# A change to a kernel

A Trainium2 kernel in Tile. Each change is traced through the code before it is run; then its result is given, and at the end why.

## The inputs

From the reference program:

~~~python
kernel_name = 'mk_decoder_postln_d1_seqx_r4_9ea57d'
~~~

The reference program's inputs, by name, type and shape:

~~~text
x: float32 [8, 256, 512]
ctx_2048: float32 [8, 256, 512]
mask_BxS2_ik0: int32 [8, 256]
L0_attn_W_Q: float32 [16, 512, 128]
L0_attn_W_K: float32 [16, 512, 128]
L0_attn_W_V: float32 [16, 512, 128]
L0_attn_W_O: float32 [16, 128, 512]
L0_attn_b_Q: float32 [16, 128]
L0_attn_b_K: float32 [16, 128]
L0_attn_b_V: float32 [16, 128]
L0_attn_b_O: float32 [512]
L0_xattn_Wq: float32 [512, 512]
L0_xattn_bq: float32 [512]
L0_xattn_Wk: float32 [512, 512]
L0_xattn_bk: float32 [512]
L0_xattn_Wv: float32 [512, 512]
L0_xattn_bv: float32 [512]
L0_xattn_Wo: float32 [512, 512]
L0_xattn_bo: float32 [512]
L0_xattn_ln_gamma: float32 [512]
L0_xattn_ln_beta: float32 [512]
L0_xattn_residual_scale: float32 []
L0_ffn_w1: float32 [2048, 512]
L0_ffn_b1: float32 [2048]
L0_ffn_gamma: float32 [2048]
L0_ffn_beta: float32 [2048]
L0_ffn_w2: float32 [512, 2048]
L0_ffn_b2: float32 [512]
~~~

## The kernel

This version passes the check below. Parts that the changes do not touch are left out, as marked.

~~~python
from bisect import insort
from contextlib import ExitStack
import math
import concourse.bass as bass
import concourse.tile as tile
from concourse import mybir
from concourse.masks import make_identity
from concourse._compat import with_exitstack
F32 = mybir.dt.float32
F32R = mybir.dt.float32r
BF16 = mybir.dt.bfloat16
F16 = mybir.dt.float16
I32 = mybir.dt.int32
AF = mybir.ActivationFunctionType
ALU = mybir.AluOpType
AX = mybir.AxisListType
B, S, D = 8, 256, 512
NH, DH = 16, 128
XH, XD = 16, 32
FF = 2048
NTOK = B * S
NT = NTOK // 128
NBP = 4
NHP = NH // 2
HP = 1024
MAGIC = 12582912.0
HALF = 1536.0
WARM = 14
MASKED = -1e30
EPS = 1e-5
E50 = math.exp(50.0)
EM50 = math.exp(-50.0)
PLAN = {
# ... lines 34 to 36 left out
    "off": {"c": {0: -8, 3: -8, 4: 26, 5: 10, 6: -12, 7: 5, 8: 5, 9: -3}, "f": {0: -6, 2: 8, 4: 7, 7: 4, 8: 8, 9: -9, 10: -12, 11: -1, 12: -14, 13:
# ... lines 38 to 44 left out
        -5}},
    "lim": {"wqraw": 1, "kvp": 2, "kvs": 4, "cr": 2, "woraw": 1, "x1T": 2, "tp": 3, "qst": 2, "qp": 4, "kx": 1, "vx": 1, "u": 2, "rr": 1, "den": 2,
        "pt": 2, "sc": 2, "av": 1, "rp": 2, "cT": 4, "d": 4, "xq": 2, "xT": 3, "xo": 1, "b1r": 1, "xx": 1, "h": 4, "hq": 3, "hT": 2, "y": 3, "up": 2,
        "dn": 3},
# ... lines 49 to 51 left out
SCHED = {
    "first": (
        "Q000 Q100 Q001 WK w00 u00 Q101 w10 u10 WV r00 R00 BA r10 Q010 Q011 w01 u01 H00 L00 Q110 R10 Q111 w11 u11 H10 L10 r01 V0 v0 V1 v1 "
        "X0 V2 v2 V3 v3 X1 R01 H01 L01 r11 R11 H11 L11 f0 f2 BW"
    ),
    "unit": (
        "Q000 s00 Q001 a00 s01 a01 w00 Q010 u00 S0 BA s10 r00 Q011 m0 o00- o01- a10 w01 d00- R00 X0 s11 r01 H00 x0 a11 "
        "o10- Q100 S1 Q101 u01 o11- w10 d01- L00 n0 m1 R01 r10 H01 BP N0 u10 R10 L01 x1 BK Q110 n1 Q111 w11 t00 d11- "
        "t01 V0 v0 BV H10 c01 k01 u11 r11 V1 v1 c00 V2 k00 N1 X1 f0 z00 G0 z01 y0 t10 t11 c10 R11 c11 V3 H11 l0 k10 k11 "
        "L10 L11 v2 z10 z11 G1 y1 d10- v3 BW f2 l1"
    ),
}
def f32(ap):
    return ap.bitcast(F32)
@with_exitstack
def decoder_kernel(ctx: ExitStack, tc: tile.TileContext, a, out):
    nc = tc.nc
    PSUM = bass.MemoryType.PSUM
    DRAM = bass.MemoryType.DRAM
    const = ctx.enter_context(tc.tile_pool(name="const", bufs=1))
    keep = ctx.enter_context(tc.tile_pool(name="keep", bufs=2))
    self_attn = ExitStack()
    sb = self_attn.enter_context(tc.tile_pool(name="sb", bufs=2))
    dram = ctx.enter_context(tc.tile_pool(name="dram", bufs=1, space=DRAM))
    pp = self_attn.enter_context(tc.tile_pool(name="pp", bufs=2, space=PSUM))
    BUFS = {"w": 5, "xt": 2, "raw": 3, "rf": 3, "rh": 3, "ve": 3, "vf": 3, "wf": 3, "sw": 3, "u": 4, "aw": 2, "e": 2, "sg": 2, "wt": 3, "z": 2,
            "bc": 3, "bv": 2, "sm": 8}
    PBUFS = {"pj": 3, "sc": 1, "wt": 2, "z": 1, "po": 1}
    mark, ends = [0], {}
    def in_order(names):
        ins = list(nc.cur_bb.bb.instructions)
        new = ins[mark[0]:]
        mark[0] = len(ins)
        for i in new:
            e = str(i.engine).split(".")[-1]
            if e in names:
                if e in ends:
                    tc.add_manual_dep(i, ends[e].name, mybir.DependencyInfo(mybir.DependencyClass.NoSync, mybir.DependencyReason.DATA), reason="order")
                ends[e] = i
    def T(tag, shape, dt=F32, name=None):
        return (keep if tag in ("w", "xt") else sb).tile(shape, dt, name=name or tag, tag=tag, bufs=BUFS.get(tag, 1))
    def PS(tag, shape):
        return pp.tile(shape, F32, name="p" + tag, tag="p" + tag, bufs=PBUFS[tag])
    ident = const.tile([128, 128], F32, name="ident")
    make_identity(nc, ident)
    ones = sb.tile([128, 128], F32, name="ones", tag="ones", bufs=1)
    nc.vector.memset(ones, 1.0)
    nhalf = const.tile([128, 1], F32, name="nhalf")
    nc.vector.memset(nhalf, -0.5)
    magic = const.tile([128, 1], F32, name="magic")
    nc.vector.memset(magic, MAGIC)
    acc = const.tile([128, NT, 512], F32, name="acc")
    half = const.tile([128, 1], F32, name="half")
    nc.vector.memset(half, HALF)
    unhalf = const.tile([128, 128], F16, name="unhalf")
    nc.vector.memset(unhalf, -HALF / 128)
    csum = const.tile([128, 512], F16, name="csum")
    wscale = const.tile([128, 4], F32, name="wscale")
    absum = sb.tile([128, 2, 8], F32, name="absum", tag="absum", bufs=1)
    a1s = const.tile([128, NT], F32, name="a1s")
    ctab = sb.tile([128, 1, 256], F32, name="ctab", tag="ctab", bufs=1)
    stab = sb.tile([128, 1, 256], F32, name="stab", tag="stab", bufs=1)
    bqk = sb.tile([128, 2, NH], F32, name="bqk", tag="bqk", bufs=1)
    bkx = const.tile([128, 4], F32, name="bkx")
    bqx = const.tile([128, 4], F32, name="bqx")
    rsc = const.tile([128, 3], F32, name="rsc")
    mki = sb.tile([128, B, 2], I32, name="mki", tag="mki", bufs=1)
    mkf = const.tile([128, B, 2], F32, name="mkf")
    xs = [dram.tile([128, 2, 4, 512], F32R, name=f"xs{i}") for i in range(NBP)]
    ks = [dram.tile([128, 4, 512], F32, name=f"ks{i}") for i in range(NBP)]
    vs = [dram.tile([128, 2, 512], F32, name=f"vs{b}") for b in range(B)]
    wq_s = [dram.tile([128, 8192], (BF16, F16)[i], name=f"wq{i}") for i in range(2)]
    def mm3(ps, lh, ll, rh, rl, first, last):
        nc.tensor.matmul(ps, lh, rh, start=first, stop=False)
        nc.tensor.matmul(ps, lh, rl, start=False, stop=False)
        nc.tensor.matmul(ps, ll, rh, start=False, stop=last)
    def raw_load(src):
        raw = T("raw", [128, 1024])
        nc.sync.dma_start(raw, src)
        return raw
    def split(hi, lo, raw, eng):
        nc.vector.tensor_copy(hi, raw)
        eng.tensor_tensor(lo, raw, f32(hi), ALU.subtract)
    def split_w(raw, tag="w"):
        w = T(tag, [128, 2, 1024], F32R)
        split(w[:, 0], w[:, 1], raw, nc.vector)
        return w
    def load_w(src):
        return split_w(raw_load(src))
    def x_raws(src):
        sf = src.rearrange("p k c -> p (k c)")
        return [raw_load(sf[:, 1024 * i : 1024 * i + 1024]) for i in range(2)]
    def x_split(t, raw, i, eng):
        tf = t.rearrange("p h k c -> p h (k c)")
        cs = slice(1024 * i, 1024 * i + 1024)
        split(tf[:, 0, cs], tf[:, 1, cs], raw, eng)
    def load_x(src, eng):
        raws = x_raws(src)
        t = T("xt", [128, 2, 4, 512], F32R)
        for i in range(2):
            x_split(t, raws[i], i, eng)
        return t
    def bcast(tag, name, n=512):
        t = T(tag, [128, n], name=name)
        nc.sync.dma_start(t, a[name].to_broadcast([128, n]))
        return t
    def wchunk(wi, c):
        return raw_load(a[f"w{wi + 1}T"][:, 1024 * c : 1024 * c + 1024])
    def wq_abs(raw, wi, c):
        nc.scalar.activation(raw, raw, AF.Abs, accum_out=absum[:, wi, c : c + 1])
    def wq_tot(wi):
        wq_t[wi] = T("sm", [128, 1], name="tot")
        nc.vector.tensor_reduce(wq_t[wi], absum[:, wi], AX.X, ALU.add)
    def wq_mean(wi):
        ps = PS("pj", [128, 512])
        nc.tensor.matmul(ps[:, 0:1], ones, wq_t[wi], start=True, stop=True)
        nc.vector.tensor_scalar(wscale[:, wi : wi + 1], ps[:, 0:1], 1.0 / (FF * D), 1e-5, ALU.mult, ALU.max)
        nc.vector.reciprocal(wscale[:, 2 + wi : 3 + wi], wscale[:, wi : wi + 1])
    def wq_round(raw, wi, c):
        nc.vector.tensor_scalar(raw, raw, wscale[:, 2 + wi : 3 + wi], 1.0, ALU.mult, ALU.min)
        nc.vector.tensor_scalar(raw, raw, -1.0, MAGIC, ALU.max, ALU.add)
        q = T("bc", [128, 1024], (BF16, F16)[wi], name="wqt")
        nc.vector.tensor_scalar(q, raw, -MAGIC, None, ALU.add)
        nc.sync.dma_start(wq_s[wi][:, 1024 * c : 1024 * c + 1024], q)
    wq_t = {}
    def setup_consts():
        nc.sync.dma_start(ctab[:, 0], a["ctab"])
        nc.sync.dma_start(stab[:, 0], a["stab"])
        nc.sync.dma_start(bqk, a["bqk"])
    def setup_late():
        nc.sync.dma_start(bkx, a["bkx"])
        nc.sync.dma_start(bqx, a["bqx"])
        nc.sync.dma_start(mki, a["maskT"])
        nc.sync.dma_start(rsc[:, 0:1], a["rs"].to_broadcast([128, 1]))
    def setup_late2():
        nc.vector.tensor_scalar(rsc[:, 0:1], rsc[:, 0:1], 0.0, 0.3, ALU.max, ALU.min)
        nc.vector.tensor_tensor(rsc[:, 1:2], rsc[:, 0:1], rsc[:, 0:1], ALU.mult)
        nc.vector.tensor_copy(mkf, mki)
        nc.vector.tensor_scalar(mkf, mkf, 0.5, E50, ALU.is_gt, ALU.mult)
        nc.vector.tensor_scalar(mkf, mkf, EM50, None, ALU.max)
    def init_acc(bp):
        ts_ = slice(4 * bp, 4 * bp + 4)
        nc.sync.dma_start(acc[:, ts_], a["xn"][:, ts_])
    hw, kv0 = {}, {}
    def load_hp(hp, n, raw=None):
        hw.setdefault(hp, {})[n] = split_w(raw_load(a[n][hp]) if raw is None else raw)
        if n == "wV":
            bvh = T("bv", [128, 256])
            nc.sync.dma_start(bvh, a["bV"][:, 256 * hp : 256 * hp + 256].to_broadcast([128, 256]))
            hw[hp]["bv"] = bvh
    def v3(t):
        return t.rearrange("p (b c) -> p b c", b=2)
    class Unit:
        def __init__(self, hp, bp):
            self.hp, self.bp = hp, bp
            self.r, self.at, self.ps, self.sw, self.u, self.v = {}, {}, {}, {}, {}, {}
        def load(self):
            self.xt = T("xt", [128, 2, 4, 512], F32R)
            nc.sync.dma_start(f32(self.xt[:]), f32(xs[self.bp][:]))
        def first(self, k, raw, wraw):
            if k == 0:
                self.xt = T("xt", [128, 2, 4, 512], F32R)
                hw.setdefault(0, {})["wQ"] = T("w", [128, 2, 1024], F32R)
            w = hw[0]["wQ"].rearrange("p h (k c) -> p h k c", k=4)[:, :, k]
            wr, xr = wraw[:, 256 * k : 256 * k + 256], raw[:, 512 * (k % 2) : 512 * (k % 2) + 512]
            nc.vector.tensor_copy(w[:, 0], wr)
            nc.scalar.copy(self.xt[:, 0, k], xr)
            nc.vector.tensor_tensor(w[:, 1], wr, f32(w[:, 0]), ALU.subtract)
            nc.vector.tensor_tensor(self.xt[:, 1, k], xr, f32(self.xt[:, 0, k]), ALU.subtract)
        def xload(self):
            self.raws = x_raws(a["xT"][self.bp])
        def xsplit(self, i):
            if i == 0:
                self.xt = T("xt", [128, 2, 4, 512], F32R)
            x_split(self.xt, self.raws[i], i, nc.vector)
        def qk(self, h, i, half):
            w = hw[self.hp]["wK" if i else "wQ"].rearrange("p h (k c) -> p h k c", k=4)
            xt = self.xt
            if half == 0:
                self.ps[h, i] = PS("pj", [128, 512])
            ps = self.ps[h, i]
            cs = slice(128 * h, 128 * h + 128)
            for k in (2 * half, 2 * half + 1):
                mm3(ps, w[:, 0, k, cs], w[:, 1, k, cs], xt[:, 0, k], xt[:, 1, k], k == 0, k == 3)
        def bias(self, h, i):
            return bqk[:, i, 2 * self.hp + h : 2 * self.hp + h + 1]
        def swap(self, h, i):
            ps, bias = self.ps[h, i], self.bias(h, i)
            sw = T("sw", [128, 512])
            self.sw[h, i] = sw
            nc.scalar.activation(sw[0:64], ps[64:128], AF.Identity, bias=bias[64:128])
            nc.scalar.activation(sw[64:128], ps[0:64], AF.Identity, bias=bias[0:64])
        def rcos(self, h, i):
            u = T("u", [128, 512])
            self.u[h, i] = u
            nc.vector.scalar_tensor_tensor(v3(u), v3(self.ps.pop((h, i))), self.bias(h, i), ctab.to_broadcast([128, 2, 256]), ALU.add, ALU.mult)
        def rsin(self, h, i):
            sw = self.sw[h, i]
            nc.gpsimd.tensor_tensor(v3(sw), v3(sw), stab.to_broadcast([128, 2, 256]), ALU.mult)
        def radd(self, h, i):
            u, sw = v3(self.u[h, i]), v3(self.sw.pop((h, i)))
            if i == 0:
                self.r[h] = T("rf", [128, 2, 256]), T("rh", [128, 1536], F32R)
                nc.gpsimd.tensor_tensor(v3(self.r[h][0][:, 0]), u[:, :, 0:128], sw[:, :, 0:128], ALU.add)
                u, sw = u[:, :, 128:256], sw[:, :, 128:256]
            nc.gpsimd.tensor_tensor(u, u, sw, ALU.add)
        def parts(self, h, i):
            c, n = ((0, 256), (512, 512))[i]
            r = self.r[h][1]
            return [v3(r[:, c + n * j : c + n * j + n]) for j in range(2)]
        def rhi(self, h, i):
            u = v3(self.u[h, i])
            nc.scalar.copy(self.parts(h, i)[0], u if i else u[:, :, 128:256])
        def rlo(self, h, i):
            u = v3(self.u.pop((h, i)))
            hi, lo = self.parts(h, i)
            if i:
                nc.vector.tensor_copy(v3(self.r[h][0][:, 1]), u[:, :, 0:128])
            (nc.gpsimd if i else nc.vector).tensor_tensor(lo, u if i else u[:, :, 128:256], f32(hi), ALU.subtract)
        def vp(self, t):
            wv = hw[self.hp]["wV"].rearrange("p h (k c) -> p h k c", k=4)
            self.ps["v", t] = PS("pj", [128, 512])
            ps = self.ps["v", t]
            ts_ = slice(128 * t, 128 * t + 128)
            for k in range(4):
                mm3(ps[:, 0:256], self.xt[:, 0, k, ts_], self.xt[:, 1, k, ts_], wv[:, 0, k], wv[:, 1, k], k == 0, k == 3)
        def vev(self, t):
            ps, bv = self.ps.pop(("v", t))[:, 0:256], hw[self.hp]["bv"]
            if t % 2:
                nc.vector.tensor_tensor(self.v[t // 2][1], ps, bv, ALU.add)
            else:
                self.v[t // 2] = T("ve", [128, 2, 256], F32R), T("vf", [128, 256])
                self.u["v", t] = T("u", [128, 256], name="vtmp")
                nc.vector.tensor_tensor(self.u["v", t], ps, bv, ALU.add)
        def vsp(self, t):
            v, vt = self.v[t // 2][0], self.u.pop(("v", t))
            nc.scalar.copy(v[:, 0], vt)
            nc.gpsimd.tensor_tensor(v[:, 1], vt, f32(v[:, 0]), ALU.subtract)
        def sc(self, b2, h):
            (qh, ql), (kh, kl) = self.parts(h, 0), self.parts(h, 1)
            q0, k0 = [v3(self.r[h][0][:, i]) for i in range(2)]
            sc = PS("sc", [128, 384])
            nc.tensor.matmul(sc[:, 0:128], q0[:, b2], k0[:, b2], start=True, stop=True)
            mm3(sc[:, 128:384], qh[:, b2], ql[:, b2], kh[:, b2], kl[:, b2], True, True)
            self.ps["s", b2, h] = sc
        def sev(self, b2, h):
            if h == 0:
                self.at[b2] = [T("aw", [128, 2, 3, 128]), T("sg", [128, 2, 3, 128], BF16)]
            aw, sg = self.at[b2]
            sc3 = self.ps.pop(("s", b2, h)).rearrange("p (a c) -> p a c", a=3)
            nc.scalar.activation(aw[:, h], sc3, AF.Abs, scale=1.0 / math.sqrt(DH))
            nc.scalar.activation(sg[:, h], sc3, AF.Sign)
        def sel(self, b2):
            aw = self.at[b2][0]
            for blk in (0, 2):
                nc.gpsimd.affine_select(aw[:, :, blk], aw[:, :, blk], pattern=[[0, 2], [-1, 128]],
                                        compare_op=ALU.is_ge, fill=MASKED, base=0, channel_multiplier=1)
        def smax(self, b2):
            aw, sg = self.at[b2]
            nm = T("sm", [128, 2, 2], name="nm")
            nc.vector.tensor_reduce(nm[:, :, 0], aw[:, :, 0], AX.X, ALU.max, negate=True)
            nc.vector.tensor_reduce(nm[:, :, 1], aw[:, :, 1:3].rearrange("p h a c -> p h (a c)"), AX.X, ALU.max, negate=True)
            self.at[b2] = [aw, sg, nm]
        def sexp(self, b2):
            aw, sg, nm = self.at[b2]
            rd = T("sm", [128, 2, 2], name="rd")
            for h in range(2):
                for i, blk in ((0, slice(0, 1)), (1, slice(1, 3))):
                    nc.scalar.activation(aw[:, h, blk], aw[:, h, blk], AF.Exp, bias=nm[:, h, i : i + 1], accum_out=rd[:, h, i : i + 1])
            self.at[b2] = [aw, sg, rd]
        def ssum(self, b2):
            rd = self.at[b2][2]
            nc.vector.tensor_scalar(rd, rd, 1e-6, None, ALU.add)
            nc.vector.reciprocal(rd, rd)
        def snorm(self, b2):
            aw, sg, rd = self.at[b2]
            e = T("e", [128, 2, 3, 128])
            for h in range(2):
                for i, blk in ((0, slice(0, 1)), (1, slice(1, 3))):
                    nc.vector.scalar_tensor_tensor(e[:, h, blk], aw[:, h, blk], rd[:, h, i : i + 1], sg[:, h, blk], ALU.mult, ALU.mult)
            self.at[b2] = [e, {}]
        def tr(self, b2, h):
            e, wt = self.at[b2]
            wps = PS("wt", [128, 3, 128])
            for i in range(3):
                nc.tensor.transpose(wps[:, i], e[:, h, i], ident)
            wt[h] = wps
        def tcp(self, b2, h):
            wt, wf = T("wt", [128, 4, 128], F32R), T("wf", [128, 128])
            d = self.at[b2][1]
            nc.scalar.copy(wt[:, 0:2], d[h][:, 0:2])
            nc.scalar.copy(wf, d[h][:, 2])
            d[h] = (d[h], wt, wf)
        def tlo(self, b2, h):
            d = self.at[b2][1]
            ps, wt, wf = d[h]
            nc.vector.tensor_tensor(wt[:, 2:4], ps[:, 0:2], f32(wt[:, 0:2]), ALU.subtract)
            d[h] = (wt, wf)
        def zv(self, b2, h):
            if h == 0:
                self.ps["z", b2] = PS("z", [128, 2, 256])
            zps = self.ps["z", b2]
            (wt, wf), (v, vf) = self.at[b2][1][h], self.v[b2]
            vh = slice(128 * h, 128 * h + 128)
            mm3(zps[:, h], v[:, 0, vh], v[:, 1, vh], wt[:, 0:2], wt[:, 2:4], True, False)
            nc.tensor.matmul(zps[:, h, 128:256], vf[:, vh], wf, start=False, stop=True)
        def zhi(self, b2):
            z = T("z", [128, 2, 2, 256], F32R)
            nc.scalar.copy(z[:, 0], self.ps["z", b2])
            self.at[b2] = [z]
        def zlo(self, b2):
            z = self.at[b2][0]
            nc.vector.tensor_tensor(z[:, 1], self.ps.pop(("z", b2)), f32(z[:, 0]), ALU.subtract)
        def op(self, b2, t):
            z = self.at[b2][0]
            wo = hw[self.hp]["wO"].rearrange("p h (k c) -> p h k c", k=2)
            ps = PS(("po", "z")[t], [128, 512])
            ts_ = slice(128 * t, 128 * t + 128)
            for h in range(2):
                mm3(ps, z[:, 0, h, ts_], z[:, 1, h, ts_], wo[:, 0, h], wo[:, 1, h], h == 0, h == 1)
            self.ps["o", b2, t] = ps
        def oacc(self, b2, t):
            tt = 4 * self.bp + 2 * b2 + t
            nc.vector.tensor_tensor(acc[:, tt], acc[:, tt], self.ps.pop(("o", b2, t)), ALU.add)
    def kpart(w, k):
        v = w[k // 2].rearrange("p h (k c) -> p h k c", k=2)
        return v[:, 0, k % 2], v[:, 1, k % 2]
    def kproj(ps, xt, wk, m):
        mc = slice(128 * m, 128 * m + 128)
        for k in range(4):
            wh, wl = kpart(wk, k)
            mm3(ps, wh[:, mc], wl[:, mc], xt[:, 0, k], xt[:, 1, k], k == 0, k == 3)
    def vproj(ps, xt, wv, t):
        ts_ = slice(128 * t, 128 * t + 128)
        for k in range(4):
            wh, wl = kpart(wv, k)
            mm3(ps, xt[:, 0, k, ts_], xt[:, 1, k, ts_], wh, wl, k == 0, k == 3)
    units = [Unit(hp, bp) for hp in range(NHP) for bp in range(NBP)]
    def run(fs):
        for f in fs:
            f()
    ATT = {"s": "sc", "a": "sev", "S": "sel", "m": "smax", "x": "sexp", "n": "ssum", "N": "snorm", "t": "tr", "c": "tcp", "k": "tlo",
           "z": "zv", "y": "zhi", "l": "zlo", "o": "op", "d": "oacc"}
    PRJ = {"w": "swap", "u": "rcos", "r": "rsin", "R": "radd", "H": "rhi", "L": "rlo", "f": "vsp", "Q": "qk", "V": "vp", "v": "vev"}
    def emit(spec, u, p, q, extra):
        for w in spec.split():
            if w[0] in PRJ:
                if u is not None:
                    getattr(u, PRJ[w[0]])(*[int(c) for c in w[1:]])
            elif w[0] in ATT:
                x = q if w[-1] == "-" else p
                if x is not None:
                    getattr(x, ATT[w[0]])(*[int(c) for c in w[1:].rstrip("-")])
            else:
                run(extra.get(w, []))
    bo = {}
    def add_bo(t):
        nc.gpsimd.tensor_tensor(acc[:, t], acc[:, t], bo["t"], ALU.add)
    A0 = 6
    def background(ui):
        u = units[ui]
        ex = {k: [] for k in ("BA", "BK", "BV", "BW", "X0", "X1", "G0", "G1", "BP", "WK", "WV")}
        if ui == 0:
            ex["WK"].append(lambda: load_hp(0, "wK", first["wK"]))
            ex["WV"].append(lambda: load_hp(0, "wV", first["wV"]))
        nx = units[ui + 1] if ui + 1 < len(units) else None
        if nx is not None and nx.hp == 0:
            ex["BA"].append(nx.xload)
            for i in range(2):
                ex[f"X{i}"].append(lambda i=i: nx.xsplit(i))
        elif nx is not None:
            ex["BA"].append(nx.load)
        if u.hp == 0:
            ex["BA" if ui else "X1"].append(lambda: init_acc(u.bp))
            ex["BA" if ui else "X1"].append(lambda: nc.sync.dma_start(f32(xs[u.bp][:]), f32(u.xt[:])))
        for n, hp, k0, k1 in ([("wO", u.hp, "BA", "BW")], [], [("wQ", u.hp + 1, "BA", "BW")],
                              [("wK", u.hp + 1, "BA", "BK"), ("wV", u.hp + 1, "BV", "BW")])[u.bp]:
            if (ui or n == "wO") and hp < NHP:
                raws = {}
                ex[k0].append(lambda n=n, hp=hp, raws=raws: raws.update(w=raw_load(a[n][hp])))
                ex[k1].append(lambda n=n, hp=hp, raws=raws: load_hp(hp, n, raws["w"]))
        for u0, per, f in ((A0, 2, wq_abs), (A0 + 10, 1, wq_round)):
            if u0 <= ui < u0 + 16 // per:
                for j in range(per):
                    i = per * (ui - u0) + j
                    rr = {}
                    ex["BA"].append(lambda i=i, rr=rr: rr.update(w=wchunk(i // 8, i % 8)))
                    ex[f"G{j}"].append(lambda i=i, rr=rr, f=f: f(rr["w"], i // 8, i % 8))
        if ui == 1:
            ex["BA"].append(lambda: bo.update(t=bcast("bc", "bO")))
        if ui == len(units) - 2:
            ex["BA"].append(lambda: kv0.update(wk0r=raw_load(a["wkx"][:, 0:1024])))
            ex["BW"].append(lambda: kv0.update(wk0=split_w(kv0["wk0r"])))
        if ui == len(units) - 1:
            ex["BA"].append(lambda: kv0.update(cr=x_raws(a["ctxT"][0]), wk1r=raw_load(a["wkx"][:, 1024:2048])))
            def ctx_split(i):
                if i == 0:
                    kv0["ctx"] = T("xt", [128, 2, 4, 512], F32R)
                x_split(kv0["ctx"], kv0["cr"][i], i, (nc.vector, nc.gpsimd)[i])
                kv0[f"wv{i}r"] = raw_load(a["wvx"][:, 1024 * i : 1024 * i + 1024])
            for i in range(2):
                ex[f"X{i}"].append(lambda i=i: ctx_split(i))
            for k, n in (("BK", "wk1"), ("BV", "wv0"), ("BW", "wv1")):
                ex[k].append(lambda n=n: kv0.update({n: split_w(kv0[n + "r"])}))
        if ui == 4:
            ex["BA"].append(setup_late)
        if ui == 5:
            ex["G0"].append(setup_late2)
        if ui in (A0 + 8, A0 + 9):
            ex["G0"] += [lambda wi=wi: (wq_tot, wq_mean)[ui - A0 - 8](wi) for wi in range(2)]
        if A0 + 2 <= ui < A0 + 18:
            ex["BP"].append(lambda: add_bo(ui - A0 - 2))
        return ex
    warm = PS("po", [128, 512])
    for i in range(WARM):
        nc.tensor.matmul(warm[:, 0:128], ones, ident, start=True, stop=True)
    nc.scalar.copy(T("sm", [128, 1]), nhalf)
    wraw, xraw = T("raw", [128, 1024]), [T("raw", [128, 1024]) for i in range(2)]
    x0 = a["xT"][0].rearrange("p k c -> p (k c)")
    for k in range(4):
        nc.sync.dma_start(wraw[:, 256 * k : 256 * k + 256], a["wQ"][0][:, 256 * k : 256 * k + 256])
        nc.sync.dma_start(xraw[k // 2][:, 512 * (k % 2) : 512 * (k % 2) + 512], x0[:, 512 * k : 512 * k + 512])
    setup_consts()
    first = {}
    for n in ("wK", "wV"):
        first[n] = T("z", [128, 1024])
        nc.sync.dma_start(first[n], a[n][0])
    for k in range(4):
        units[0].first(k, xraw[k // 2], wraw)
    for ui, u in enumerate(units):
        emit(SCHED["unit" if ui else "first"], u, units[ui - 1] if ui > 0 else None, units[ui - 2] if ui > 1 else None, background(ui))
        if ui == 0:
            in_order(["PE", "Activation", "DVE", "Pool", "SP"])
    prev, before = (units[-1], units[-2]) if units else (None, None)
    in_order(["Activation", "DVE", "Pool", "SP"])
    wk, wv, ctx0 = [kv0[f"wk{i}"] for i in range(2)], [kv0[f"wv{i}"] for i in range(2)], kv0["ctx"]
    bv0 = bcast("aw", "bvx")
    tail = ["s00 a00 o00- d00-", "s01 a01 S0 m0 o01- d01-", "s10 a10 x0 o10- d10- n0 N0", "s11 a11 S1 o11- d11-", "t00 t01 c00 c01 k00 k01 m1 x1",
            "z00 z01 y0 l0 n1 N1", "t10 t11 c10 c11 k10 k11", "z10 z11 y1 l1"]
    ctx1 = load_x(a["ctxT"][1], nc.gpsimd)
    for i in range(8):
        ps = PS("pj", [128, 512])
        st = T("rh", [128, 512], name="kv")
        if i < 4:
            kproj(ps, ctx0, wk, i)
            nc.scalar.activation(st, ps, AF.Identity, bias=bkx[:, i : i + 1])
            nc.sync.dma_start(ks[0][:, i], st)
        else:
            vproj(ps, ctx0, wv, i - 4)
            nc.vector.tensor_tensor(st, ps, bv0, ALU.add)
            nc.sync.dma_start(vs[(i - 4) // 2][:, i % 2], st)
        emit(tail[i], None, prev, before, {})
    emit("o00- d00- o01- d01- o10- d10- o11- d11-", None, None, prev, {})
    self_attn.close()
    in_order([])
    post = ctx.enter_context(tc.tile_pool(name="post", bufs=1))
    px = ctx.enter_context(tc.tile_pool(name="px", bufs=1, space=PSUM))
    CAP = {"w": 5, "xt": 2, "mv": 12, "D": 2, "B": 4, **PLAN["cap"]}
    LIM = {"sc": 2, "up": 2, "den": 1, "rr": 1, "wqraw": 1, "woraw": 1, "b1r": 1, "xT": 1, **PLAN["lim"]}
    kinds, maker, count = {}, {}, {}
    H, steps, tiles, unit, last, readers = {}, [], {}, [None], {}, {}
    class Step:
        pass
    def tile_(key, groups, shape, dt=F32):
        tiles[key] = [groups.split(), shape, dt, []]
        kinds.setdefault(key.rstrip("0123456789"), []).append(key)
    def S(opts, rd=(), wr=(), new=(), table=None):
        s = Step()
        s.start, s.table, s.label = None, table, (unit[0][0], count.setdefault(unit[0], 0))
        count[unit[0]] += 1
        s.i, s.opts, s.unit, s.new, s.deps, s.after = len(steps), opts, unit[0], list(new), set(), set()
        for k in rd:
            if k in last:
                s.deps.add(last[k])
            readers.setdefault(k, []).append(s)
        for k in wr:
            if k in last:
                s.deps.add(last[k])
            s.deps.update(readers.get(k, ()))
        for k in wr:
            last[k], readers[k] = s, []
        s.deps.discard(s)
        new = list(new)
        for k in {k.split("/")[0] for k in (*rd, *wr)}:
            if k in tiles:
                tiles[k][3].append(s)
                if k in new:
                    maker[k] = s
                elif k in maker:
                    s.after.add(maker[k])
        steps.append(s)
        return s
    def load(key, src, us=2.8, rd=(), part="", f=lambda t: t):
        S([("SP", us, lambda: nc.sync.dma_start(f(H[key]), src))], rd=rd, wr=[key + part], new=[] if key in made else [key])
        made.add(key)
    made = set()
    def mk(key, groups, shape, dt=F32):
        tile_(key, groups, shape, dt)
    def new(key):
        if key in made:
            return []
        made.add(key)
        return [key]
    def const_row(n, src):
        H[n] = post.tile([128, 512], F32, name=n, tag=n, bufs=1)
        S([("SP", 1.4, lambda: nc.sync.dma_start(H[n], a[src].to_broadcast([128, 512])))], rd=["kv:1"], wr=[n])
    def weight(n, i, src, groups):
        key, raw = f"{n}{i}", f"{n}raw{i}"
        mk(raw, "p4", [128, 1024])
        mk(key, groups, [128, 2, 1024], F32R)
        load(raw, a[src][:, 1024 * i : 1024 * i + 1024], rd=["kv:2"] if n == "wo" else [])
        S([("DVE+", 0.62, lambda: nc.vector.tensor_copy(H[key][:, 0], H[raw]))], rd=[raw], wr=[key + "/h"], new=new(key))
        S([(e, us, lambda g=g: g.tensor_tensor(H[key][:, 1], H[raw], f32(H[key][:, 0]), ALU.subtract))
           for e, us, g in (("DVE+", 1.2, nc.vector), ("POOL", 2.6, nc.gpsimd))], rd=[raw, key + "/h"], wr=[key + "/l"])
    def wkeys(n):
        return [f"{n}{i}/{p}" for i in range(2) for p in "hl"]
    def kp(n, k):
        v = H[f"{n}{k // 2}"].rearrange("p h (k c) -> p h k c", k=2)
        return v[:, 0, k % 2], v[:, 1, k % 2]
    def bank(key, groups="B D", shape=(128, 512), dt=F32):
        tile_(key, groups, list(shape), dt)
    def stats(src, mv):
        nc.vector.bn_stats(mv[:, 4:10], src)
        nc.vector.bn_aggr(mv[:, 0:2], mv[:, 4:10])
    def rstd(mv):
        nc.gpsimd.tensor_scalar(mv[:, 2:3], mv[:, 1:2], EPS, None, ALU.add)
        nc.gpsimd.tensor_tensor(mv[:, 3:4], mv[:, 2:3], nhalf, ALU.pow)
    def shift(mv):
        nc.vector.tensor_scalar(mv[:, 2:3], mv[:, 0:1], mv[:, 3:4], -1.0, ALU.mult, ALU.mult)
    def kv(bp):
        unit[0] = ("kv", bp)
        cx = f"ctx{bp}"
        if bp > 1:
            mk(cx, "xt", [128, 2, 4, 512], F32R)
            src = a["ctxT"][bp].rearrange("p k c -> p (k c)")
            for i in range(2):
                raw, cs = f"cr{bp}{i}", slice(1024 * i, 1024 * i + 1024)
                mk(raw, "p4", [128, 1024])
                load(raw, src[:, cs])
                def part(p, cs=cs):
                    return H[cx].rearrange("p h k c -> p h (k c)")[:, p, cs]
# ... lines 593 to 597 left out
        for i in range(8):
# ... lines 599 to 601 left out
            if i < 4:
                S([("PE", 2.8, lambda i=i, ps=ps: kproj(H[ps], H[cx], wk, i))], rd=ckeys + ["wk0", "wk1"], wr=[ps], new=[ps])
                S([("ACT", 0.58, lambda i=i, ps=ps, st=st: nc.scalar.activation(H[st], H[ps], AF.Identity, bias=bkx[:, i : i + 1]))],
                  rd=[ps], wr=[st] + ([f"kv:{i}"] if bp == 1 else []), new=[st])
                S([("SP", 1.4, lambda i=i, st=st: nc.sync.dma_start(ks[bp][:, i], H[st]))], rd=[st], wr=[f"ks{bp}:{i}"])
            else:
                t = i - 4
                S([("PE", 2.8, lambda t=t, ps=ps: vproj(H[ps], H[cx], wv, t))], rd=ckeys + ["wv0", "wv1"], wr=[ps], new=[ps])
                S([("DVE", 0.62, lambda ps=ps, st=st: nc.vector.tensor_tensor(H[st], H[ps], H["bvb"], ALU.add))],
                  rd=[ps, "bvb"], wr=[st], new=[st])
                S([("SP", 1.4, lambda t=t, st=st: nc.sync.dma_start(vs[2 * bp + t // 2][:, t % 2], H[st]))], rd=[st], wr=[f"vs{2 * bp + t // 2}:{t % 2}"])
    def q(b):
        unit[0] = ("q", b)
# ... lines 615 to 627 left out
            def tps(tt=tt, ps=ps):
                for k in range(4):
                    nc.tensor.transpose(H[ps][:, k], acc[:, tt, 128 * k : 128 * k + 128], ident)
# ... lines 631 to 639 left out
            def proj(m=m, ps=ps):
                mc = slice(128 * m, 128 * m + 128)
                for k in range(4):
                    wh, wl = kp("wq", k)
                    mm3(H[ps], wh[:, mc], wl[:, mc], H[x1][:, 0, k], H[x1][:, 1, k], k == 0, k == 3)
# ... lines 645 to 652 left out
    def x(b):
        unit[0] = ("x", b)
        bp, b2 = b // 2, b % 2
        qx, kx, vx, u, den, rr, rs = [f"{n}{b}" for n in ("qst", "kx", "vx", "u", "den", "rr", "rs")]
        mk(kx, "p4", [128, 4, 256])
        mk(vx, "p4", [128, 2, 512])
        mk(u, "p4 p8", [128, 4, 256])
        mk(rr, "p2", [128, 256])
        mk(rs, "p2", [128, 256], F32R)
        load(kx, ks[bp][:, :, 256 * b2 : 256 * b2 + 256], rd=["kv:2"] + [f"ks{bp}:{m}" for m in range(4)])
        load(vx, vs[b][:], rd=["kv:2"] + [f"vs{b}:{t}" for t in range(2)])
        bank(den, "B", [128, 256])
        for m in range(4):
# ... lines 666 to 672 left out
            def score(m=m, sc=sc):
                for kt in range(2):
                    for j in range(4):
                        p_ = slice(32 * j, 32 * j + 32)
                        nc.tensor.matmul(H[sc[j // 2]][:, j % 2, kt], H[kx][p_, m, 128 * kt : 128 * kt + 128], H[qx][p_, m], start=True, stop=True)
# ... lines 678 to 682 left out
            for kt in range(2):
                S([("DVE+", 0.68, lambda pt=pt, kt=kt: nc.vector.tensor_scalar(H[pt][:, kt], H[pt][:, kt], EM50, mkf[:, b, kt : kt + 1], ALU.max, ALU.min))],
                  rd=[f"{pt}/0", f"{pt}/1"], wr=[f"{pt}/c{kt}"])
            def avs(m=m, pt=pt, av=av):
                for kt in range(2):
                    for j in range(4):
                        h = 4 * m + j
                        nc.tensor.matmul(H[av][32 * j : 32 * j + 32, m % 2], H[vx][:, kt, 32 * h : 32 * h + 32], H[pt][:, kt, j], start=kt == 0, stop=kt == 1)
                for kt in range(2):
                    for j in range(4):
                        nc.tensor.matmul(H[den][32 * j : 32 * j + 32], H["esel"][:, m], H[pt][:, kt, j], start=m == 0 and kt == 0, stop=m == 3 and kt == 1)
            S([("PE", 1.95, avs)], rd=[f"{pt}/c0", f"{pt}/c1", vx, "esel"], wr=[f"{av}/{m % 2}", f"{den}"] + ([f"{u}/0"] if m == 1 else []),
              new=new(av) + new(den) + (new(u) if m == 1 else []))
            if m % 2:
                g = m // 2
                S([("ACT", 0.49, lambda g=g, av=av: nc.scalar.copy(H[u][:, 2 * g : 2 * g + 2], H[av])),
                   ("DVE", 0.61, lambda g=g, av=av: nc.vector.tensor_copy(H[u][:, 2 * g : 2 * g + 2], H[av]))],
                  rd=[f"{av}/0", f"{av}/1"], wr=[f"{u}/{g}"])
        S([("ACT", 0.33, lambda: nc.scalar.activation(H[rr], H[den], AF.Identity, scale=1.0 + 1e-8))], rd=[den], wr=[rr], new=[rr])
        S([("DVE", 1.7, lambda: nc.vector.reciprocal(H[rr], H[rr]))], wr=[rr])
        S([("DVE+", 0.3, lambda: nc.vector.tensor_copy(H[rs], H[rr])), ("ACT", 0.4, lambda: nc.scalar.copy(H[rs], H[rr]))], rd=[rr], wr=[rs], new=[rs])
        S([("DVE+", 0.4, lambda: nc.vector.scalar_tensor_tensor(H[rs], f32(H[rs]), H["lorow"], H[rr], ALU.mult, ALU.add))], rd=[rr, "lorow"], wr=[rs])
        for g in range(2):
            rp = f"rp{b}{g}"
            bank(rp, "B D", [128, 2, 256])
            def spread(g=g, rp=rp):
                for c in range(2):
                    nc.tensor.matmul(H[rp][:, c], H["rsel"][:, 2 * g + c], H[rs], start=True, stop=True)
# ... lines 711 to 713 left out
        for qi in range(2):
# ... lines 715 to 724 left out
            def uq(qi=qi):
                return H[u][:, :, 128 * qi : 128 * qi + 128]
# ... lines 727 to 730 left out
            def oproj(cT=cT, ps=ps):
                for k in range(4):
                    wh, wl = kp("wo", k)
                    mm3(H[ps], H[cT][:, 0, k], H[cT][:, 1, k], wh, wl, k == 0, False)
                nc.tensor.matmul(H[ps], H["one"], H["bo"], start=False, stop=True)
            S([("PE", 3.3, oproj)], rd=[f"{cT}/h", f"{cT}/l", "one", "bo"] + wkeys("wo"), wr=[ps], new=[ps])
            S([("DVE", 0.8, lambda ps=ps, m1=m1: stats(H[ps], H[m1]))], rd=[ps], wr=[m1], new=[m1])
            def scale1(m1=m1):
                mv = H[m1]
                nc.gpsimd.tensor_scalar(mv[:, 2:3], mv[:, 1:2], rsc[:, 1:2], EPS, ALU.mult, ALU.add)
                nc.gpsimd.tensor_tensor(mv[:, 3:4], mv[:, 2:3], nhalf, ALU.pow)
                nc.gpsimd.tensor_tensor(mv[:, 3:4], mv[:, 3:4], rsc[:, 0:1], ALU.mult)
# ... lines 743 to 752 left out
            def absmax(tt=tt, m2=m2):
                s = H[m2]
                nc.vector.tensor_reduce(s[:, 10:11], acc[:, tt], AX.X, ALU.max, apply_absolute_value=True)
                nc.vector.tensor_scalar(s[:, 10:11], s[:, 10:11], EPS, 1.0 / 127.0, ALU.max, ALU.mult)
                nc.vector.reciprocal(s[:, 11:12], s[:, 10:11])
            S([("DVE", 0.85, absmax)], rd=[A], wr=[f"{m2}/s"])
            def inverse(tt=tt, m2=m2, xq=xq):
                s, xq = H[m2], H[xq]
                nc.gpsimd.tensor_tensor(a1s[:, tt : tt + 1], s[:, 10:11], wscale[:, 0:1], ALU.mult)
                nc.gpsimd.memset(xq[:, 512:640], 0.0)
                inv = s[:, 12:13]
                nc.gpsimd.tensor_tensor(inv, s[:, 11:12], wscale[:, 2:3], ALU.mult)
                for n in (3, 2, 1):
                    c0 = 512 + 33 * (3 - n)
                    nc.gpsimd.tensor_copy(xq[:, c0 : c0 + 32 * n - 31 : 32], inv.to_broadcast([128, n]))
                    if n > 1:
                        nc.gpsimd.tensor_tensor(inv, inv, xq[:, c0 : c0 + 1], ALU.subtract)
# ... lines 770 to 772 left out
            S([(e, us, lambda tt=tt, g=g: g.tensor_tensor(acc[:, tt], acc[:, tt], H["b2b"], ALU.add))
               for e, us, g in (("POOL", 1.3, nc.gpsimd), ("DVE+", 0.65, nc.vector))], rd=["b2b"], wr=[A])
            S([("DVE+", 0.36, lambda d=d, xq=xq: nc.vector.tensor_scalar(H[xq][:, 0:512], H[d], MAGIC + 127.0, -MAGIC, ALU.min, ALU.add))],
              rd=[d], wr=[f"{xq}/q"], new=new(xq))
            S([("SP", 1.6, lambda xq=xq, xT=xT: nc.sync.dma_start_transpose(H[xT], H[xq]))], rd=[f"{xq}/i", f"{xq}/q"], wr=[xT, "dmat"], new=[xT])
            S([("SP", 0.9, lambda tt=tt, xT=xT: nc.sync.dma_start(xqs[tt], H[xT]))], rd=[xT], wr=[f"xqs{tt}"])
    def ffn_tables():
        unit[0] = ("w", 0)
        for wi in range(2):
            key = f"fw{wi}"
            mk(key, "xt", [128, 8192], (BF16, F16)[wi])
            for c in range(4):
                cs = slice(2048 * c, 2048 * c + 2048)
                load(key, wq_s[wi][:, cs], 2.8, rd=["ks3:0"], part=f"/{c}", f=lambda t, cs=cs: t[:, cs])
        for n in ("g2", "be2"):
            mk(n, "w", [128, 2048])
# ... lines 789 to 794 left out
            def rows(r=r, cs=cs):
                t, b1s = H[r], H["b1s"]
                for n in (96, 64, 32):
                    nc.vector.tensor_copy(b1s[0:n, cs], t[0:n])
                    if n > 32:
                        nc.vector.tensor_tensor(t[0 : n - 32], t[0 : n - 32], b1s[0 : n - 32, cs], ALU.subtract)
            S([("DVE+", 2.5, rows)], wr=[r, f"b1s/{c}"], new=new("b1s"))
        bank("csp")
        mk("cone", "p2", [128, 128], F16)
        S([("POOL", 0.3, lambda: nc.gpsimd.memset(H["cone"], 1.0))], wr=["cone"], new=new("cone"))
        def sums():
            for k in range(16):
                nc.tensor.matmul(H["csp"], H["cone"], H["fw1"][:, 512 * k : 512 * k + 512], start=k == 0, stop=k == 15)
        S([("PE", 3.6, sums)], rd=["cone"] + [f"fw1/{c}" for c in range(4)], wr=["csp"], new=["csp"])
        S([("DVE", 0.6, lambda: nc.vector.tensor_copy(csum, H["csp"]))], rd=["csp"], wr=["csum"])
    def ffn(tt):
        unit[0] = ("f", tt)
        x2, h, st, hq, hT, dn, y, my = [f"{n}{tt}" for n in ("xx", "h", "fs", "hq", "hT", "dn", "y", "my")]
        mk(x2, "p2", [128, 5, 128], BF16)
        mk(h, "w p8" if tt >= PLAN["hx"] else "w", [128, 2048])
        mk(st, "mv", [128, 16])
        mk(hq, "p4 w", [128, 2048], F16)
        mk(hT, "p4 w", [128, 16, 128], F16)
        mk(y, "p2", [128, 512])
        mk(my, "mv", [128, 16])
# ... lines 820 to 823 left out
            def up(g=g, ps=ps):
                for c in range(2):
                    o = H[ps][:, 512 * c : 512 * c + 512]
                    f0 = 1024 * g + 512 * c
                    for k in range(4):
                        nc.tensor.matmul(o, H[x2][:, k], H["fw0"][:, 2048 * k + f0 : 2048 * k + f0 + 512], start=k == 0, stop=False)
                    nc.tensor.matmul(o, H[x2][0:96, 4], H["b1s"][:, f0 : f0 + 512], start=False, stop=True)
# ... lines 831 to 835 left out
        def mean():
            nc.vector.tensor_scalar(H[st][:, 2:4], H[st][:, 0:2], -1.0 / FF, 0.0, ALU.mult, ALU.add, accum_out=H[st][:, 4:5])
# ... lines 838 to 841 left out
        def spread():
            s = H[st]
            nc.gpsimd.tensor_scalar(s[:, 5:6], s[:, 5:6], 1.0 / FF, EPS, ALU.mult, ALU.add)
            nc.gpsimd.tensor_tensor(s[:, 6:7], s[:, 5:6], nhalf, ALU.pow)
            nc.gpsimd.tensor_tensor(s[:, 7:8], s[:, 4:5], s[:, 6:7], ALU.mult)
# ... lines 847 to 850 left out
        if tt in PLAN["dve"]:
            S([("DVE+", 1.22, lambda: nc.vector.scalar_tensor_tensor(H[h][:, lo], H[h][:, lo], H[st][:, 4:5], H["g2"][:, lo], ALU.add, ALU.mult))],
              rd=[f"{st}/m", "g2", hq], wr=[hh[0]])
            S([("DVE+", 1.25, lambda: nc.vector.scalar_tensor_tensor(H[h][:, lo], H[h][:, lo], H[st][:, 6:7], H["be2"][:, lo], ALU.mult, ALU.add))],
              rd=[f"{st}/q", "be2"], wr=[hh[0]])
        else:
            S([("ACT", 1.15, lambda: nc.scalar.activation(H[h][:, lo], H[h][:, lo], AF.Identity, bias=H[st][:, 7:8], scale=H[st][:, 6:7]))],
              rd=[f"{st}/q"], wr=[hh[0]])
# ... lines 859 to 865 left out
        def scale():
            s = H[st]
            nc.vector.tensor_tensor(s[:, 8:9], s[:, 8:9], s[:, 9:10], ALU.max)
            nc.vector.tensor_scalar(s[:, 8:9], s[:, 8:9], EPS, 1.0 / 127.0, ALU.max, ALU.mult)
            nc.vector.reciprocal(s[:, 9:10], s[:, 8:9])
# ... lines 871 to 878 left out
        def down(ks_):
            for k in ks_:
                nc.tensor.matmul(H[dn], H[hT][:, k], H["fw1"][:, 512 * k : 512 * k + 512], start=k == 0, stop=False)
            if 15 in ks_:
                nc.tensor.matmul(H[dn], unhalf, csum, start=False, stop=True)
# ... lines 884 to 890 left out
                def turn(c=c, tr=tr):
                    for k in range(8):
                        nc.tensor.transpose(H[tr][:, k], H[hq][:, 1024 * c + 128 * k : 1024 * c + 128 * k + 128], H[f"idn{tt}"])
# ... lines 894 to 907 left out
    xqs = [dram.tile([128, 5, 128], BF16, name=f"xqs{t}") for t in range(NT)]
# ... lines 909 to 925 left out
    for n, shape, dt in (("bo", [128, 512], F32R), ("one", [128, 128], F32R), ("esel", [128, 4, 32], F32), ("rsel", [128, 4, 128], F32R)):
        H[n] = post.tile(shape, dt, name=n, tag=n, bufs=1)
    mk("bor", "p2", [128, 512])
    load("bor", a["box"].to_broadcast([128, 512]), 1.4, rd=["kv:1"])
    def bo_split():
        nc.vector.tensor_copy(H["bo"], H["bor"])
        nc.vector.tensor_tensor(H["bo"][32:64], H["bor"][32:64], f32(H["bo"][32:64]), ALU.subtract)
    S([("DVE+", 1.2, bo_split)], rd=["bor"], wr=["bo"])
    mk("onez", "p2", [128, 128])
    def one_make():
        z = H["onez"]
        nc.gpsimd.memset(z, 0.0)
        nc.gpsimd.memset(z[0:1], 1.0)
        nc.gpsimd.memset(z[32:33], 1.0)
    S([("POOL", 0.6, one_make)], wr=["onez"], new=new("onez"))
    S([("DVE", 0.2, lambda: nc.vector.tensor_copy(H["one"], H["onez"]))], rd=["onez"], wr=["one"])
    def esel_make():
        nc.gpsimd.memset(H["esel"], 0.0)
        for m in range(4):
            nc.gpsimd.memset(H["esel"][:, m, 8 * m : 8 * m + 8], 1.0)
    S([("POOL", 0.8, esel_make)], wr=["esel"])
    H["lorow"] = rsc[:, 2:3]
    def rsel_make():
        for m in range(4):
            first, second = [ident[:, 8 * m + i : 128 : 32].rearrange("p (j o) -> p j o", o=1).to_broadcast([128, 4, 32]) for i in range(2)]
            nc.vector.tensor_tensor(H["rsel"][:, m].rearrange("p (j d) -> p j d", d=32), first, second, ALU.add)
        nc.vector.tensor_reduce(H["lorow"], ident[:, 0:128:8], AX.X, ALU.add)
        nc.vector.tensor_scalar(H["lorow"], H["lorow"], -1.0, None, ALU.add)
# ... lines 954 to 972 left out
    LAG = {"PE": 0.22, "ACT": 0.16, "DVE": 0.14, "POOL": 0.12, "SP": 0.1}
    ISSUE, LATENCY, SWITCH = 0.4, 2.0, 1.3
# ... lines 975 to 994 left out
    def places(s):
        got, n, alive, where = dict(avail), {}, {}, {}
        for k in s.new:
            d = kind[k]
            g = next((g for g in tiles[k][0] if got[g] > 0), None)
            if g is None or kinds[d][made_of[d] + n.get(d, 0)] != k or live[d] + n.get(d, 0) >= LIM.get(d, 99):
                return None
            got[g] -= 1
            n[d] = n.get(d, 0) + 1
            where[k] = g
        return where
# ... lines 1006 to 1072 left out
    for s in done:
        for k in s.new:
            g = place[k]
            p = px if g in ("D", "B") else keep if g in ("w", "xt") else post
            H[k] = p.tile(tiles[k][1], tiles[k][2], name=k, tag=g, bufs=CAP[g])
        s.fn()
    in_order(["PE", "Activation", "DVE", "Pool", "SP"])
def kernel(**inputs):
# ... lines 1081 to 1085 left out
    def colsT(x):
        return x.reshape(NBP, 512, 4, 128).transpose(0, 3, 2, 1)
    perm = np.concatenate([np.arange(0, DH, 2), np.arange(1, DH, 2)])
    def whead(w):
        return w.reshape(NHP, 2, 4, 128, DH).transpose(0, 3, 2, 1, 4).reshape(NHP, 128, 1024)
    def wlin(w):
        n = w.shape[0]
        return w.T.reshape(-1, 128, n).transpose(1, 0, 2).reshape(128, -1)
# ... lines 1094 to 1133 left out
    aps = {k: nc.dram_tensor(k, v.shape, mybir.dt.from_np(v.dtype), kind="ExternalInput").ap() for k, v in arrays.items()}
    out = nc.dram_tensor("out_0_dram", (NT, 128, 512), F32, kind="ExternalOutput").ap()
# ... lines 1136 to 1140 left out
~~~

## The check

Each version is built for the chip and then run in the instruction-level simulator with its race detector on. The run must end, and the outputs must be finite and agree with the reference within bounds. A version can fail by a data race, a semaphore race, a deadlock, NaN or inf, wrong values, a read of memory that it has not written, or a refusal by the build. The simulator fills memory that was never written with NaN and refuses most reads of bytes that still belong to an earlier tile. Tile gives a tile its slot at its first write; tiles of one tag take their slots in the order in which the code first writes them, while other ready work may be reordered; a deadlock over slots is found when the kernel is built.

## Change 1, to the kernel above

~~~diff
--- before.py
+++ after.py
@@ -167,12 +167,15 @@
         nc.tensor.matmul(ps[:, 0:1], ones, wq_t[wi], start=True, stop=True)
         nc.vector.tensor_scalar(wscale[:, wi : wi + 1], ps[:, 0:1], 1.0 / (FF * D), 1e-5, ALU.mult, ALU.max)
         nc.vector.reciprocal(wscale[:, 2 + wi : 3 + wi], wscale[:, wi : wi + 1])
-    def wq_round(raw, wi, c):
-        nc.vector.tensor_scalar(raw, raw, wscale[:, 2 + wi : 3 + wi], 1.0, ALU.mult, ALU.min)
-        nc.vector.tensor_scalar(raw, raw, -1.0, MAGIC, ALU.max, ALU.add)
-        q = T("bc", [128, 1024], (BF16, F16)[wi], name="wqt")
-        nc.vector.tensor_scalar(q, raw, -MAGIC, None, ALU.add)
-        nc.sync.dma_start(wq_s[wi][:, 1024 * c : 1024 * c + 1024], q)
+    def wq_round(raw, wi, c, step):
+        if step == 0:
+            nc.vector.tensor_scalar(raw, raw, wscale[:, 2 + wi : 3 + wi], 1.0, ALU.mult, ALU.min)
+        elif step == 1:
+            nc.vector.tensor_scalar(raw, raw, -1.0, MAGIC, ALU.max, ALU.add)
+        else:
+            q = T("bc", [128, 1024], (BF16, F16)[wi], name="wqt")
+            nc.vector.tensor_scalar(q, raw, -MAGIC, None, ALU.add)
+            nc.sync.dma_start(wq_s[wi][:, 1024 * c : 1024 * c + 1024], q)
     wq_t = {}
     def setup_consts():
         nc.sync.dma_start(ctab[:, 0], a["ctab"])
@@ -430,29 +433,32 @@
                 raws = {}
                 ex[k0].append(lambda n=n, hp=hp, raws=raws: raws.update(w=raw_load(a[n][hp])))
                 ex[k1].append(lambda n=n, hp=hp, raws=raws: load_hp(hp, n, raws["w"]))
-        for u0, per, f in ((A0, 2, wq_abs), (A0 + 10, 1, wq_round)):
-            if u0 <= ui < u0 + 16 // per:
-                for j in range(per):
-                    i = per * (ui - u0) + j
-                    rr = {}
-                    ex["BA"].append(lambda i=i, rr=rr: rr.update(w=wchunk(i // 8, i % 8)))
-                    ex[f"G{j}"].append(lambda i=i, rr=rr, f=f: f(rr["w"], i // 8, i % 8))
+        if A0 <= ui < A0 + 8:
+            for j in range(2):
+                i = 2 * (ui - A0) + j
+                rr = {}
+                ex["BA"].append(lambda i=i, rr=rr: rr.update(w=wchunk(i // 8, i % 8)))
+                ex[f"G{j}"].append(lambda i=i, rr=rr: wq_abs(rr["w"], i // 8, i % 8))
+        if A0 + 10 <= ui < A0 + 26:
+            i, rr = ui - A0 - 10, {}
+            ex["BA"].append(lambda: rr.update(w=wchunk(i // 8, i % 8)))
+            for step, k in enumerate(("G0", "G1", "BW")):
+                ex[k].append(lambda step=step: wq_round(rr["w"], i // 8, i % 8, step))
         if ui == 1:
             ex["BA"].append(lambda: bo.update(t=bcast("bc", "bO")))
         if ui == len(units) - 2:
             ex["BA"].append(lambda: kv0.update(wk0r=raw_load(a["wkx"][:, 0:1024])))
             ex["BW"].append(lambda: kv0.update(wk0=split_w(kv0["wk0r"])))
         if ui == len(units) - 1:
-            ex["BA"].append(lambda: kv0.update(cr=x_raws(a["ctxT"][0]), wk1r=raw_load(a["wkx"][:, 1024:2048])))
+            ex["BA"].append(lambda: kv0.update(cr=x_raws(a["ctxT"][0])))
             def ctx_split(i):
                 if i == 0:
                     kv0["ctx"] = T("xt", [128, 2, 4, 512], F32R)
                 x_split(kv0["ctx"], kv0["cr"][i], i, (nc.vector, nc.gpsimd)[i])
-                kv0[f"wv{i}r"] = raw_load(a["wvx"][:, 1024 * i : 1024 * i + 1024])
             for i in range(2):
                 ex[f"X{i}"].append(lambda i=i: ctx_split(i))
-            for k, n in (("BK", "wk1"), ("BV", "wv0"), ("BW", "wv1")):
-                ex[k].append(lambda n=n: kv0.update({n: split_w(kv0[n + "r"])}))
+            ex["X0"].append(lambda: kv0.update(wk1r=raw_load(a["wkx"][:, 1024:2048])))
+            ex["BW"].append(lambda: kv0.update(wk1=split_w(kv0["wk1r"])))
         if ui == 4:
             ex["BA"].append(setup_late)
         if ui == 5:
@@ -484,7 +490,8 @@
             in_order(["PE", "Activation", "DVE", "Pool", "SP"])
     prev, before = (units[-1], units[-2]) if units else (None, None)
     in_order(["Activation", "DVE", "Pool", "SP"])
-    wk, wv, ctx0 = [kv0[f"wk{i}"] for i in range(2)], [kv0[f"wv{i}"] for i in range(2)], kv0["ctx"]
+    wk, ctx0 = [kv0[f"wk{i}"] for i in range(2)], kv0["ctx"]
+    wv = [load_w(a["wvx"][:, 1024 * i : 1024 * i + 1024]) for i in range(2)]
     bv0 = bcast("aw", "bvx")
     tail = ["s00 a00 o00- d00-", "s01 a01 S0 m0 o01- d01-", "s10 a10 x0 o10- d10- n0 N0", "s11 a11 S1 o11- d11-", "t00 t01 c00 c01 k00 k01 m1 x1",
             "z00 z01 y0 l0 n1 N1", "t10 t11 c10 c11 k10 k11", "z10 z11 y1 l1"]
~~~

### Trace

**Step 1. The hunks, in order.**
- Hunk 1: `wq_round` gains `step`. Steps 0 and 1 are in-place DVE ops on a `raw` tile. Step 2 makes the `bc` tile `wqt` and stores it to DRAM `wq_s[wi]`, columns `1024*c` to `1024*c+1024`.
- Hunk 2a: the shared abs/round loop becomes two blocks. Abs covers ui 6–13; round covers ui 16–31 with its steps at `G0`, `G1`, `BW`. The `raw` tile now lives from `BA` to `BW`.
- Hunk 2b, last unit: `wk1r` is loaded at `X0`, not `BA`; its split moves from `BK` to `BW`; the `wv0`/`wv1` loads and splits leave the unit.
- Hunk 3: `wv` is made by two `load_w` calls after the loop (tags `raw`, `w`).

**Step 2. The order of the hooks.** In `SCHED["unit"]` they come as BA, X0, BP, BK, BV, X1, G0, G1, BW. So steps 0, 1, 2 run in that order on one tile, all on DVE. Tile tracks the in-place dependences and makes the waits. `wscale` columns 2 and 3 are written by `wq_mean` at ui 15, before the first step 0 at ui 16. The operands are the old ones, so their legality is unchanged.

**Step 3. Can three `raw` slots hold the longer lives?**
- ui 16 (bp 0): wO raw and the chunk, both to BW. Two slots.
- ui 19 (bp 3): wK raw (BA to BK), the chunk (BA to BW), wV raw (BV to BW). At most three, and at BV only the chunk is live.
- ui 30: the chunk and `wk0r`, both to BW. Its wQ for hp 8 is excluded by `hp < NHP`.
- ui 31: at BA the chunk, cr0, cr1, which makes three. At X0, `ctx_split(0)` is appended before the `wk1r` load, so cr0's last readers precede the new tile. Live then: chunk, cr1, wk1r. X1 ends cr1.

Every slot that is needed is released by an instruction earlier in program order, and the order edges of `in_order` run forward, so no cycle forms over `raw`.

**Step 4. Do five `w` slots hold?** At ui 31 wQ7, wK7, wV7, wO7 and wk0 are live. wk1 is first written at BW, after Q101 (wQ7's last use). wv0 can follow Q111 (wK7's last use) and wv1 can follow V3 (wV7's last use). Only wO7 is still needed by the tail's `op`. The order wk0, wk1, wv0, wv1 is the old one. After the loop the raws are wv0, wv1 and the two of `ctx1`; the fourth needs wv0's raw, which the DVE split ends. `vproj(ps, ctx0, wv, i - 4)` first reads `wv` at i = 4, after both `load_w` calls have written it. Closed by `wv = [load_w(...)...]`, which stands before the loop over i.

Whether a left-out line reads `kv0["wv0"]`, a key that is now gone, cannot be seen; nothing rests on it.

**Step 5. The `bc` tag.** `wqt` moves from G0 to BW. `bo["t"]` keeps one of three slots until ui 23 (`A0 + 2 <= ui < A0 + 18`), leaving two for one `wqt` per unit. Each is released by its store. No shortage arises.

**Step 6. Which names do the new lambdas bind?** The old code bound everything with defaults: `lambda i=i, rr=rr, f=f`. The new code has:

`i, rr = ui - A0 - 10, {}`
`ex["BA"].append(lambda: rr.update(w=wchunk(i // 8, i % 8)))`
`ex[k].append(lambda step=step: wq_round(rr["w"], i // 8, i % 8, step))`

Only `step` is bound by default. `i` and `rr` are cells of the `background` call, read when `emit` runs the hooks, after `background(ui)` has returned. Does a later line in the same call rebind them?
- `rr`: its other assignment is in the abs block, ui 6–13, never the same call. Safe.
- `i`: `for i in range(2)` for `nx.xsplit` comes earlier and needs `nx.hp == 0`. The abs block is again exclusive. The third is under `if ui == len(units) - 1:`, after the round block: `for i in range(2): ex[f"X{i}"].append(lambda i=i: ctx_split(i))`. This is a plain loop in `background`'s own scope, so it rebinds the cell. The `i` of `def ctx_split(i)` is a separate parameter, but the loop's is not.

**Step 7. The trips with numbers.**
- ui 16: i = 0, wi 0, c 0. Nothing rebinds `i`. Right.
- ui 23: i = 7, wi 0, c 7. Right.
- ui 24: i = 8, wi 1, c 0. Right.
- ui 30: i = 14, wi 1, c 6. Right; the `len(units) - 2` branch uses no `i`.
- ui 31: i is set to 15 (wi 1, c 7), then the `ctx_split` loop leaves it at 1. When `emit` calls the BA hook, `wchunk(0, 1)` loads w1T's chunk 1. All three steps run with wi 0, c 1, and the store goes to `wq_s[0][:, 1024:2048]`.

So `wq_s[0]` chunk 1 is written twice, with the same source and scale, hence the same values; both stores go through tracked DRAM tile accesses. `wq_s[1][:, 7168:8192]` is written by nobody: its only printed writer is `wq_round`, and i = 15 never occurs.

**Step 8. Who reads the hole?** `ffn_tables` for wi = 1, c = 3 has `cs = slice(6144, 8192)` and loads `wq_s[1][:, 6144:8192]` into `fw1`. Columns 6144–7167 come from i = 14; 7168–8191 were never written. Some lines of `ffn_tables` are left out, but this load is printed. The DRAM tile `wq1` belongs to the kernel, so the unwritten bytes hold the simulator's NaN fill.

Beyond the load, `sums` reads `H["fw1"][:, 512 * k : 512 * k + 512]` for k = 14 and 15 (7168 to 8192), so `csp` and `csum` would be NaN. `down` reads the same columns for every token tile. The fault does not depend on the schedule.

**Step 9. Forecast.** Slots, step order and the moved `wv` splits hold up. The late-bound `i` in the last unit is certain on every schedule: the last 1024 columns of the second quantised weight are never stored, and the table load then reads them. The first fault met is that read of never-written DRAM; NaN in `csum` and the outputs is its consequence, so E is the next most likely label. Finite wrong values are unlikely, since the missing chunk is NaN fill and the duplicated one is rewritten with equal values. The forecast is a failure by reading unwritten memory.

Verdict before the run: it reads memory that it has not written, or goes out of bounds (chance of passing: 3 in 100).

### Result

The version produced NaN or inf.

~~~text
NonfiniteError: wq1_114 has 131072 nan elements, 50%
~~~

## Trying a fix

Steps 6 to 8 found this fault. In `NonfiniteError: wq1_114 has 131072 nan elements, 50%`, 131072 is 128 × 1024, the unstored chunk, half of the 2048-column load. Defaults for `i` and `rr` at the round hooks must keep 15; renaming the later loop would leave the lambdas late-bound.

~~~diff
--- before.py
+++ after.py
@@ -442,7 +442,7 @@
         if A0 + 10 <= ui < A0 + 26:
             i, rr = ui - A0 - 10, {}
-            ex["BA"].append(lambda: rr.update(w=wchunk(i // 8, i % 8)))
+            ex["BA"].append(lambda i=i, rr=rr: rr.update(w=wchunk(i // 8, i % 8)))
             for step, k in enumerate(("G0", "G1", "BW")):
-                ex[k].append(lambda step=step: wq_round(rr["w"], i // 8, i % 8, step))
+                ex[k].append(lambda i=i, rr=rr, step=step: wq_round(rr["w"], i // 8, i % 8, step))
         if ui == 1:
             ex["BA"].append(lambda: bo.update(t=bcast("bc", "bO")))
~~~

The defaults freeze `i` at 15 before the `ctx_split` loop runs, so the last unit stores `wq_s[1][:, 7168:8192]` and every chunk is written once. The patch adds no tile, so the counts for `raw`, `w` and `bc` stay as traced. The remaining risk is a fault after the table load that the NaN hid, in the tail with the moved `wv` splits; those orders look sound, so a pass is expected. Chance of passing: 92 in 100.

The patched version passed the check.

The run confirms the cause: with `i=i, rr=rr` bound and nothing else altered, the patched version passed, though it was not run on a chip. The patch cures the fault, adds no ordering, and gives up nothing of the change: rounding stays spread over `G0`, `G1` and `BW`, and the `wv` splits stay after the loop. No run tested those parts alone. Renaming the variable of the later `ctx_split` loop would also have kept `i` at 15, since no other line after the round block in that call rebinds it. The try placed the tail with the moved `wv` splits after the table load; in the code it stands before that load.

## Why change 1 failed

Python's late binding decides this, not a rule of the chip. A lambda without a default reads `i` when `emit` runs it, after `background(ui)` has returned. The earlier kernel was protected by the defaults `i=i, rr=rr`. A chip would be harmed (not run): no store fills those bytes, so `csum` and every `down` would use whatever DRAM held.

The trace in hindsight. The forecast had the fault right but its label wrong: the verdict named a read of unwritten memory, and the check reported NaN, which step 9 ranked second. Steps 6 and 7 hold and decide the case, and step 8's hole of columns 7168 to 8191 fits the reported size. Step 9's choice of label is false: the NaN fill was reported as NaN in the DRAM tile itself, before `csum` or the outputs. The patched version shows that the slots and orders that steps 3 to 5 judged sound cause no failure in the simulator, since it keeps the later rounding steps and the moved `wv` splits. The doubt in step 4 about left-out readers of `kv0["wv0"]` also closes there.

To carry over. When closures are made to run later, check every free variable for a rebinding between the making and the run, by a later line or a later trip of a loop, and trace the trip in which that rebinding happens.
